# A change to a kernel

A Trainium2 kernel in raw Bass. Each change is traced through the code before it is run; then its result is given, and at the end why.

## The inputs

The reference program's inputs, by name, type and shape:

~~~text
x: float32 [2, 256, 256]
ctx_1024: float32 [2, 4096, 256]
mask_1x1xSxS2_bk1: bool [1, 1, 256, 4096]
L0_xattn_w_q: float32 [256, 256]
L0_xattn_b_q: float32 [256]
L0_xattn_w_k: float32 [256, 256]
L0_xattn_b_k: float32 [256]
L0_xattn_w_v: float32 [256, 256]
L0_xattn_b_v: float32 [256]
L0_xattn_w_o: float32 [256, 256]
L0_xattn_b_o: float32 [256]
L0_attn_Wq: float32 [256, 256]
L0_attn_Wk: float32 [256, 256]
L0_attn_Wv: float32 [512, 256]
L0_attn_Wg: float32 [512, 256]
L0_attn_Wo: float32 [256, 512]
L0_attn_gnorm_w: float32 [128]
L0_ffn_gate_w: float32 [256, 8]
L0_ffn_gate_b: float32 [8]
L0_ffn_expert_w: float32 [8, 256, 256]
L0_ffn_expert_b: float32 [8, 256]
~~~

## The kernel

This version passes the check below. Parts that the changes do not touch are left out, as marked.

~~~python
from contextlib import ExitStack, contextmanager
import numpy as np
import concourse.bass as bass
from concourse import mybir
F32 = mybir.dt.float32
BF16 = mybir.dt.bfloat16
I32 = mybir.dt.int32
F32R = mybir.dt.float32r
U8 = mybir.dt.uint8
U16 = mybir.dt.uint16
ALU = mybir.AluOpType
ACT = mybir.ActivationFunctionType
AXX = mybir.AxisListType.X
AXXY = mybir.AxisListType.XY
P = 128
NB = 2
NQ = 256
D = 256
# ... lines 19 to 21 left out
QT = NQ // P
TT = NB * QT
KIN = D // P
KB = 7
CH = KB * P
HC = CH // 2
G = 4
# ... lines 29 to 31 left out
PADV = 32
# ... lines 33 to 40 left out
MROW = NPROD * DK
COLS = 32
KROWS = MROW + 4
# ... lines 44 to 49 left out
NE = 8
# ... lines 51 to 85 left out
    GENERAL_RING += [("m", m) for m in TILES_AT[n_]]
A0, QB, S0, OB, XB = 0, 2, 4, 6, 7
XN_BANKS = (XB, S0)
XB_USES = [("rows", 0)]
for n_ in range(NU):
    XB_USES += [("out", OUT_AT[n_])] if n_ in OUT_AT else []
    XB_USES += [("rows", ROWS_AT[n_])] if n_ in ROWS_AT else []
XB_USES += [("out", STAGES - 1)]
XB_AT = {what: n for n, what in enumerate(XB_USES)}
# ... lines 95 to 104 stand in the diff
       "prob_ready": 2 * NU, "prob_used": NU, "outT_ready": STAGES, "out_turned": STAGES, "scaled": STAGES,
       "combined": STAGES, "hide_ready": 1, "pad_taken": 1, "masks_loaded": 32, "ctx_loaded0": 16, "ctx_loaded1": 16,
       "mrows_loaded0": 8 * STAGES, "mrows_loaded1": 8 * STAGES,
       "k_stacked0": 96, "k_stacked1": 96, "k_stacked2": 96, "k_stacked3": 96,
       "dve_chain": DVE_CHAIN}
LOOP_ONLY = ("diff_ready", "alpha_ready", "scaled", "hide_ready", "pad_taken", "masks_loaded")
TURNS = [("at", 0), ("at", 1), ("n2", 0), ("n2", 1), ("at", 2), ("at", 3), ("qk", 0), ("n2", 2), ("qk", 1),
         ("n2", 3), ("qk", 2), ("qk", 3), ("y", 0), ("y", 1), ("n3", 0), ("n3", 1),
         ("y", 2), ("y", 3), ("w", 0), ("n3", 2), ("n3", 3), ("w", 2)]
# ... lines 114 to 117 left out
TB, SIDE = 0, 2
AT_BANKS = (0, 1, 5, 6)
TWO_BANKS = 6
def turn_bank(kind, t):
    n = TURN_AT[kind, t]
    return OTHER_BANK.get((kind, t), TB) if n >= TWO_BANKS else n % 2
def side_bank(kind, t):
    return {("ro", 1): RET_BANKS[0], ("ro", 3): RET_BANKS[3]}.get((kind, t), SIDE)
PAIR_BANKS = (5, 6, 1, 7)
LONE = 4
RET_BANKS = (1, 7, 3, 4)
OTHER_BANK = {("y", 1): RET_BANKS[1], ("n3", 1): RET_BANKS[1], ("y", 3): RET_BANKS[2], ("n3", 3): RET_BANKS[2]}
def ret_place(t, h):
    first = (t % QT * 2 + h % 2) * RDV
    return RET_BANKS[t // QT * 2 + h // 2], slice(first, first + RDV)
class Chunk:
    def __init__(self, sems, it, loop):
        self.sems, self.it, self.loop = sems, it, loop
# ... lines 136 to 165 left out
def build(nc, a):
    with ExitStack() as ctx:
        place = {}
        def sb(name, shape, dt=F32):
            place[name] = nc.sbuf_base
            return ctx.enter_context(nc.sbuf_tensor(name, shape, dt))
# ... lines 172 to 178 left out
        x_in = sb("x_in", [P, TT, D])
        xbo = sb("xbo", [P, TT, D])
        xn = sb("xn", [P, TT, D])
        xnT = sb("xnT", [P, KIN, TT * P])
        wq = sb("wq", [P, KIN, D])
        wk = sb("wk", [P, KIN, D])
        wv = sb("wv", [P, KIN, D])
        wo = sb("wo", [P, KIN, D])
        bq = sb("bq", [P, KIN])
        bq4 = sb("bq4", [P, KIN])
        bk = sb("bk", [P, KIN])
        bv = sb("bv", [P, KIN])
        bo_row = sb("bo_row", [P, D])
        w_late = sb("w_late", [P, KIN * (2 * D + 2 * NV) + (NV // P) * D])
        gn = sb("gn", [P, 1])
        rope = sb("rope", [P, 2, QT, RDK // 2])
# ... lines 195 to 201 stand in the diff
        signs = sb("signs", [P, 2], BF16)
        minus = sb("minus", [P, 1])
        limit = sb("limit", [1, 1])
        early_sums = sb("early_sums", [P, 3])
        odd_row = sb("odd_row", [1, 512])
        any_odd = sb("any_odd", [1, 1])
        flags = sb("flags", [P, NBLK])
        wnd = sb("wnd", [1, 12, NCH])
        first_of = sb("first_of", [1, NCH])
# ... lines 211 to 218 left out
        x1 = mask_room[:, 0:TT * D].rearrange("p (t c) -> p t c", t=TT)
        x2 = mask_room[:, TT * D:2 * TT * D].rearrange("p (t c) -> p t c", t=TT)
# ... lines 221 to 239 left out
        mpart = sb("mpart", [P, 2, QT, 4, G], BF16)
        mrows = sb("mrows", [4 * G, 2, NQ], BF16)
        acc = sb("acc", [P, STAGES, TILES, E1])
        rsum = sb("rsum", [P, STAGES, TILES])
        stats = sb("stats", [P, TT, 6])
        moments = sb("moments", [P, TT, 2])
        glog = sb("glog", [P, TT, NE])
        gexp = sb("gexp", [P, TT, NE])
        nwts = sb("nwts", [P, TT, NE])
# ... lines 249 to 255 stand in the diff
        kpart_room = kpart[:, :, :, :].rearrange("p f c k -> p (f c k)")
        qparts = [room[:, 0:3 * TT * P // 2].bitcast(BF16).rearrange("p (c t) -> p c t", c=3)
                  for room in (xbo[:, :, :].rearrange("p t c -> p (t c)"), acc[:, :, :, :].rearrange("p s i e -> p (s i e)"))]
        q_rest = prob[:, :, :].rearrange("p a b -> p (a b)")[:, (PROBS - 2) * 2 * NQ:].rearrange("p (n q) -> p n q", n=NB * KIN)
        w_ret = w_late[:, 0:KIN * (2 * D + 2 * NV)].rearrange("p (c n) -> p c n", c=KIN)
        w_reto = w_late[:, KIN * (2 * D + 2 * NV):].rearrange("p (c n) -> p c n", c=NV // P)
        half = NKEY // 4
        sums = w_late[:, 0:half].bitcast(U16)
        sums2 = w_late[:, half:half + half // 2].bitcast(U16)
# ... lines 265 to 273 left out
        w_exp = [ctx_room[:, 0:NE * D].rearrange("p (e n) -> p e n", e=NE),
                 kpart_room[:, 0:2 * NE * D].bitcast(F32).rearrange("p (e n) -> p e n", e=NE)]
        ret_cols = KIN * (2 * D + 2 * NV)
        ret_high = sb_over("kstack", 0, "ret_high", [P, KIN, 2 * D + 2 * NV])
        ret_low = sb_over("w_late", 0, "ret_low", [P, KIN, 2 * D + 2 * NV])
        exp_high = sb_over("kstack", 4 * ret_cols, "exp_high", [P, KIN, NE, D])
        exp_low = [sb_over(of, 0, f"exp_low_{of}", [P, NE, D]) for of in ("ctxT", "kpart")]
        gate_parts = sb("gate_parts", [P, KIN, 2, NE], F32R)
# ... lines 282 to 296 left out
        at_tok = late2[:, 0:TT * D].rearrange("p (t c) -> p t c", t=TT)
        y_tok = late2[:, 1024:1024 + TT * NV].rearrange("p (t c) -> p t c", t=TT)
        bank = ctx.enter_context(nc.psum_tensor("bank", [P, 8, 512], F32))
        xbank_b = bank[:, XB, :].bitcast(BF16)
        names = """rows_of_one rows_begun rows_copied x_loaded x_second index_loaded wk_loaded wq_loaded wv_loaded w_loaded wo_loaded late_loaded const_ready ident_ready ones_ready
# ... lines 302 to 305 left out
            sq_ready y_ready var_ready root_ready side_ready side_taken neg_max exp_ready w_ready pair_ready pair_read
            dve_post out_written settled windows_added ret_loaded experts_loaded split high_taken""".split()
# ... lines 308 to 326 left out
        def _(sp):
            def load_x(b, loaded):
                tiles = slice(QT * b, QT * b + QT)
# ... lines 330 to 334 left out
            load_ctx(0, slice(0, HC), s["ctx_half"])
            load_x(0, s["x_loaded"])
            load_ctx(0, slice(HC, CH), only["ctx_loaded0"])
# ... lines 338 to 347 left out
            def stack_edges(n, loaded):
                b, f = divmod(n, KIN)
                sp.dma_start(kstack[MROW:KROWS, b, f * HF:(f + 1) * HF, :], edge[:, :].unsqueeze(1).to_broadcast([KROWS - MROW, HF, CH])
# ... lines 351 to 360 left out
            def load_rows(c, st):
                b, g = divmod(st, NG)
                sp.wait_ge(*c.at("mrows_ready", st + 1))
                sp.dma_start(qstack[MROW:KROWS, G * g:G * g + G, b, :], mrows[:, st % 2, :]).then_inc(c[f"mrows_loaded{st % 2}"], 16)
            def late_weights():
                sp.dma_start(w_ret[:, :, :], a["w_ret"].rearrange("(c p) n -> p c n", p=P)).then_inc(s["ret_loaded"], 16)
                sp.dma_start(w_reto[:, :, :], a["w_reto"].rearrange("(c p) n -> p c n", p=P)).then_inc(s["late_loaded"], 16)
            def late_constants():
                sp.dma_start(bo_row[:, :], a["bo"].rearrange("(a n) -> a n", a=1).to_broadcast([P, D])).then_inc(s["w_loaded"], 16)
# ... lines 370 to 376 stand in the diff
                sp.dma_start(gb_row[:, :], a["gb"].rearrange("(a n) -> a n", a=1).to_broadcast([P, NE])).then_inc(s["late_loaded"], 16)
            def late_experts():
                sp.dma_start(w_exp[0], a["w_exp"][:, 0:P, :].rearrange("e p n -> p e n")).then_inc(s["experts_loaded"], 16)
                sp.dma_start(w_exp[1], a["w_exp"][:, P:2 * P, :].rearrange("e p n -> p e n")).then_inc(s["experts_loaded"], 16)
            def write_out():
                for t in range(TT):
                    sp.wait_ge(s["pair_read"], NE * (t + 1))
                    sp.wait_ge(s["side_taken"], SIDE_AT["bias", t // QT] + 1)
                    sp.dma_start(a["out"][t * P:(t + 1) * P, :], x_in[:, t, :]).then_inc(s["out_written"], 16)
# ... lines 386 to 398 left out
            load_ctx(1, slice(0, CH), only["ctx_loaded1"])
# ... lines 400 to 457 left out
        def _(pool):
# ... lines 459 to 468 left out
            pool.memset(edge[0:1, :], 0.0).then_inc(s["edge_ready"], 1)
            pool.wait_ge(s["edge_ready"], 2)
            pool.memset(kstack[MROW:KROWS, 0, 0:HF, :].rearrange("r h k -> r (h k)").bitcast(F32), TWO_ONES).then_inc(s["ones_ready"], 1)
            pool.wait_ge(s["ones_ready"], 1)
            def root(n, width, first=0):
                pool.wait_ge(s["var_ready"], n + 1)
                some = slice(first, first + width)
                pool.tensor_tensor(nw[:, 3, some], nw[:, 0, some], halves[:, 0:width], ALU.pow).then_inc(s["root_ready"], 1)
            def late_roots():
# ... lines 478 to 483 stand in the diff
            root(1, QT)
            pool.wait_ge(s["xn_ready"], TT)
            def scan():
                for t in range(QT):
                    pool.wait_ge(mask_loaded[t], 16)
                pool.tensor_copy(shown_late[:, :, :], mask_all[:, :, (FIRST + 1) * P:NKEY]).then_inc(s["odd_ready"], 1)
                pool.tensor_copy(hidden_early[:, :], mask_all[:, 1, EARLY // 2:EARLY]).then_inc(s["odd_ready"], 1)
            def keys_cut(c, n):
                f = n % KIN
# ... lines 493 to 504 left out
                pool.tensor_tensor(full, full, kpart[:, f, 0, :], ALU.subtract).then_inc(c["k_rest"], 1)
# ... lines 506 to 512 left out
                pool.tensor_tensor(kpart[:, f, 2, :], full, kpart[:, f, 1, :], ALU.subtract).then_inc(c["k_cut"], 1)
            def queries_cut(n):
# ... lines 515 to 519 left out
                pool.tensor_tensor(full, full, part[:, 0, :], ALU.subtract).then_inc(s["q_rest_mid"], 1)
# ... lines 521 to 523 left out
                pool.tensor_tensor(part[:, 2, :], full, part[:, 1, :], ALU.subtract).then_inc(s["q_cut"], 1)
# ... lines 525 to 536 left out
            def hide_all(c):
# ... lines 538 to 542 left out
                for kt in range(KB):
                    keys = slice(kt * P, (kt + 1) * P)
                    if kt < W0_OWN:
                        pool.tensor_scalar(hide_q[:, :, keys], mask_q[:, :, keys], HIDDEN, None, ALU.mult)
                        ins = pool.tensor_scalar(hide_k[:, kt, :], mask_k[:, kt, :], HIDDEN, None, ALU.mult)
                    else:
                        pool.tensor_scalar(hide_q[:, :, keys], mask_q[:, :, keys], pad[:, 0:1], HIDDEN, ALU.add, ALU.mult)
                        ins = pool.tensor_scalar(hide_k[:, kt, :], mask_k[:, kt, :], pad[:, 0:1], HIDDEN, ALU.add, ALU.mult)
# ... lines 551 to 559 left out
            def split_late(after):
                pool.wait_ge(s["ret_loaded"], 16)
                pool.tensor_copy(ret_high[:, :, :], w_ret[:, :, :]).then_inc(s["split"], 1)
                pool.wait_ge(s["split"], 1)
                def ret_rest(c):
                    pool.tensor_tensor(ret_low[:, c, :], w_ret[:, c, :], ret_high[:, c, :].bitcast(F32), ALU.subtract).then_inc(s["split"], 1)
                def exp_whole(c):
                    pool.tensor_copy(exp_high[:, c, :, :], w_exp[c]).then_inc(s["split"], 1)
                    pool.wait_ge(s["split"], SPLIT_EXPERT[c])
                def exp_rest(c, i):
                    some = slice(i * NE // 2, (i + 1) * NE // 2)
                    pool.tensor_tensor(exp_low[c][:, some, :], w_exp[c][:, some, :], exp_high[:, c, some, :].bitcast(F32), ALU.subtract
                                       ).then_inc(s["split"], 1)
# ... lines 573 to 575 left out
                pool.wait_ge(s["late_loaded"], 16 * LATE_LOADS)
                pool.tensor_copy(gate_parts[:, :, 0, :], w_gate[:, :, :]).then_inc(s["split"], 1)
                pool.wait_ge(s["split"], SPLIT_RET + 1)
                pool.tensor_tensor(gate_parts[:, :, 1, :], w_gate[:, :, :], gate_parts[:, :, 0, :].bitcast(F32), ALU.subtract).then_inc(s["split"], 1)
                pool.wait_ge(s["experts_loaded"], 32)
                exp_whole(0)
                exp_rest(0, 0)
                after(1)
                exp_rest(0, 1)
                exp_whole(1)
# ... lines 586 to 591 stand in the diff
                else:
                    pool.wait_ge(s["at_ready"], QT)
            with pool.If(fast > 0):
                pool.wait_ge(s["q_cut"], 3)
                pool.wait_ge(*only.at("max_cut", 2))
                keys_cut(only, 2)
                pool.wait_ge(*only.at("max_cut", 3))
                keys_cut(only, 3)
                pool.wait_ge(*only.at("max_cut", 4))
                stream_and_bias()
# ... lines 602 to 604 left out
            with pool.If(fast < 1):
# ... lines 606 to 613 left out
                with each_window(pool, count) as c:
# ... lines 615 to 617 left out
                    for st in range(STAGES):
                        pool.wait_ge(*c.at("alpha_ready", st + 1))
                        settle(pool)
                        pool.tensor_tensor(acc[:, st, :, :], acc[:, st, :, :],
                                           alpha[:, st % 4, :].unsqueeze(2).to_broadcast([P, TILES, E1]), ALU.mult).then_inc(c["scaled"], 1)
# ... lines 623 to 627 left out
        def _(pe):
# ... lines 629 to 633 left out
            def turn_first(b):
# ... lines 635 to 638 left out
                for t in range(QT):
                    pe.wait_ge(s["xn_ready"], QT * b + t + 1)
                    for f in range(KIN):
                        mm = pe.transpose(bank[:, XN_BANKS[b], f * NQ + t * P:f * NQ + (t + 1) * P], xn[:, QT * b + t, f * P:(f + 1) * P], ident[:, :])
                mm.then_inc(s["xnT_ready"], 1)
            def queries(n):
# ... lines 645 to 649 left out
                for i in range(KIN):
                    mm = pe.matmul(out, wq[:, i, f * P:(f + 1) * P], xnT[:, i, b * NQ:(b + 1) * NQ], start=(i == 0), stop=(i == KIN - 1),
                                   skip_group_check=True)
                mm.then_inc(s["q_ready"], 1)
# ... lines 654 to 666 left out
            def keys_half(c, n, h, rows=range(KIN)):
# ... lines 668 to 674 left out
                for i in rows:
                    mm = pe.matmul(bank[:, c.key_banks(n) + h, 0:HC], wk[:, i, f * P:(f + 1) * P], ctxT[:, b, i, h * HC:(h + 1) * HC],
                                   start=(i == 0), stop=(i == KIN - 1), skip_group_check=True)
                if KIN - 1 in rows:
                    mm.then_inc(c["k_ready"], 1)
# ... lines 680 to 684 left out
            def value_blocks(c, b, blocks, out):
                for k in blocks:
                    for i in range(KIN):
                        mm = pe.matmul(out[:, (k - blocks[0]) * D:(k - blocks[0] + 1) * D], ctxT[:, b, i, k * P:(k + 1) * P], wv[:, i, :],
                                       start=(i == 0), stop=(i == KIN - 1))
                mm.then_inc(c["v_ready"], 1)
# ... lines 691 to 699 left out
            def max_tile(c, m):
# ... lines 701 to 720 left out
                for half_ in range(2):
                    out = bank[:, pair + half_, 0:HC]
                    if not c.loop:
                        for j4 in range(0, P, COLS):
                            mm = pe.matmul(out[j4:j4 + COLS, :], qstack[0:MROW + 1, h, b, qt * P + j4:qt * P + j4 + COLS],
                                           kstack[0:MROW + 1, b, h, half_ * HC:(half_ + 1) * HC], start=True, stop=True,
                                           tile_position=(0, j4), skip_group_check=True)
                    else:
                        pe.matmul(out, qstack[0:MROW + 1, h, b, qt * P:(qt + 1) * P], kstack[0:MROW + 1, b, h, half_ * HC:(half_ + 1) * HC],
                                  start=True, stop=False, skip_group_check=True)
                        mm = pe.matmul(out, identb[:, :], hide_q[:, qt, half_ * HC:(half_ + 1) * HC], start=False, stop=True, skip_group_check=True)
                mm.then_inc(c["max_ready"], 1)
# ... lines 733 to 739 left out
            def turn_rows(c, st):
                pe.wait_ge(*c.at("max_cut", st + 1))
                take_last_bank(c, "rows", st)
                for qt in range(QT):
                    mm = pe.transpose(xbank_b[0:4 * G, qt * P:(qt + 1) * P],
                                      mpart[:, st % 2, qt, :, :].rearrange("p c h -> p (c h)"), identb[:, :])
                mm.then_inc(c["rows_turned"], 1)
            def first_rows():
# ... lines 748 to 751 left out
                for half_, where in enumerate((XB, OB)):
                    for hh in range(2):
                        for qt in range(QT):
                            mm = pe.matmul(bank[MROW:KROWS, where, hh * NQ + qt * P:hh * NQ + (qt + 1) * P],
                                           mpart[:, 0, qt, :, 2 * half_ + hh], identb[:, :], start=True, stop=True,
                                           tile_position=(0, MROW), skip_group_check=True)
                    mm.then_inc(only["rows_turned"] if half_ else s["rows_begun"], 1)
            def straight_rows(st):
                pe.wait_ge(*only.at("max_cut", st + 1))
                take_last_bank(only, "rows", st)
                for j in range(G):
                    for qt in range(QT):
                        mm = pe.transpose(xbank_b[MROW:KROWS, j * NQ + qt * P:j * NQ + (qt + 1) * P], mpart[:, st % 2, qt, :, j], identb[:, :],
                                          tile_position=(0, MROW))
                mm.then_inc(only["rows_turned"], 1)
            def turn_outputs(c, st):
                pe.wait_ge(*c.at("outT_ready", st + 1))
                take_last_bank(c, "out", st)
                for qt in range(QT):
                    mm = pe.transpose(bank[:, XB, qt * P:(qt + 1) * P], outT[:, st % 2, qt * P:(qt + 1) * P], ident[:, :])
                mm.then_inc(c["out_turned"], 1)
            def scores(c, u, jj):
# ... lines 774 to 787 left out
                for hh in range(2):
                    h = G * g + 2 * jj + hh
                    if not c.loop:
                        for j4 in range(0, P, COLS):
                            mm = pe.matmul(out[j4:j4 + COLS, hh * NQ:(hh + 1) * NQ], kstack[0:KROWS, b, h, kt * P + j4:kt * P + j4 + COLS],
                                           qstack[0:KROWS, h, b, :], start=True, stop=True, tile_position=(0, j4), skip_group_check=True)
                        continue
                    pe.matmul(out[:, hh * NQ:(hh + 1) * NQ], kstack[0:KROWS, b, h, kt * P:(kt + 1) * P], qstack[0:KROWS, h, b, :],
                              start=(hh == 0), stop=False, skip_group_check=True)
                if c.loop:
                    mm = pe.matmul(out, identb[:, :], hide_k[:, kt, :].unsqueeze(1).to_broadcast([P, 2, NQ]),
                                   start=False, stop=True, skip_group_check=True)
                mm.then_inc(c["score_ready"], 1)
            def weighted(c, u):
# ... lines 802 to 806 left out
                for j in range(G):
                    e = (G * g + j) * E1
                    mm = pe.matmul(bank[32 * j:32 * j + PADV, OB, 0:NQ], vals[:, b, kt, e:e + PADV],
                                   prob[:, (2 * u + j // 2) % PROBS, (j % 2) * NQ:(j % 2 + 1) * NQ], start=(kt == 0), stop=(kt == KB - 1),
                                   tile_position=(0, 32 * j), skip_group_check=True)
                mm.then_inc(c["prob_used"], 1)
# ... lines 813 to 847 left out
            def turn(kind, t, out, src, blocks, width=P):
                assert TURNS[len(turns)] == (kind, t)
                before = len(turns) - 1 if len(turns) < TWO_BANKS or (kind, t) in OTHER_BANK else len(turns)
                if before > 0:
                    pe.wait_ge(s["turn_taken"], before)
                for f in range(blocks):
                    mm = pe.transpose(out[:, f * P:(f + 1) * P], src[:, f * width:(f + 1) * width], ident[:, :])
                mm.then_inc(s["turned"], 1)
                turns.append((kind, t))
# ... lines 857 to 864 left out
            def attention_out(t):
                pe.wait_ge(s["wo_loaded"], 32)
                taken("at", t)
                for c in range(KIN):
                    mm = pe.matmul(bank[:, AT_BANKS[t], 0:D], xnT[:, c, t * P:(t + 1) * P], wo[:, c, :], start=(c == 0), stop=(c == KIN - 1))
                mm.then_inc(s["o_ready"], 1)
            def turn_at(t):
                pe.wait_ge(s["at_ready"], t + 1)
                turn("at", t, bank[:, turn_bank("at", t), :], at_tok[:, t, :], KIN)
            def turn_xn(kind, t):
                pe.wait_ge(s[kind + "_ready"], t + 1)
                turn(kind, t, bank[:, turn_bank(kind, t), :], xn[:, t, :], KIN)
            def project_ret(t, m, halves=(0, 1)):
# ... lines 878 to 880 left out
                cols = slice(m * 512, (m + 1) * 512)
# ... lines 882 to 885 left out
                for c in halves:
                    mm = pe.matmul(bank[:, 2 + m, :], xn_low[:, c, t * P:(t + 1) * P], ret_high[:, c, cols], start=False, stop=(c == KIN - 1))
                if KIN - 1 in halves:
                    mm.then_inc(s["proj_ready"], 1)
            def turn_first_half():
                pe.wait_ge(s["late_loaded"], 16 * LATE_LOADS)
                pe.wait_ge(s["split"], SPLIT_RET)
# ... lines 893 to 907 left out
            def tail_of_all(c):
                def turn_qk(t):
                    pe.wait_ge(s["rope_ready"], t + 1)
                    turn("qk", t, bank[:, TB, :], qk_rot[:, t % 2, :], 4)
# ... lines 912 to 948 left out
                def ret_values(r):
# ... lines 950 to 954 left out
                    cols = slice(h * RDV, (h + 1) * RDV)
# ... lines 956 to 958 left out
                    pe.matmul(early, w[:, 0:P], v_tok[:, 2 * b, cols], start=True, stop=True, skip_group_check=True)
                    pe.matmul(late_, w[:, P:2 * P], v_tok[:, 2 * b, cols], start=True, stop=False, skip_group_check=True)
                    pe.matmul(late_, w[:, 2 * P:3 * P], v_tok[:, 2 * b + 1, cols],
                              start=False, stop=True, skip_group_check=True).then_inc(s["ret_ready"], 1)
# ... lines 963 to 973 left out
                def retention_out(t):
# ... lines 975 to 977 left out
                    for c in range(4):
                        mm = pe.matmul(out[:, 0:D], yT[:, c, t * P:(t + 1) * P], w_reto[:, c, :], start=(c == 0), stop=(c == 3))
                    mm.then_inc(s["side_ready"], 1)
                def turn_y(t):
                    pe.wait_ge(s["y_ready"], RH * QT * (t // QT) + (RH if t % QT == 0 else RH * QT) + (RH // 2 if t % QT == 0 else 0))
                    turn("y", t, bank[:, turn_bank("y", t), :], y_tok[:, t, :], 4)
                def logits(t):
                    pe.wait_ge(s["split"], SPLIT_ALL)
                    taken("n3", t)
                    out = side("logit", t)
                    for c in range(KIN):
                        both = gate_parts[:, c, :, :].rearrange("p i e -> p (i e)")
                        for i, part in enumerate((xn_high, xn_low)):
                            mm = pe.matmul(out[:, 0:2 * NE], part[:, c, t * P:(t + 1) * P], both, start=(c == i == 0), stop=(c == i == KIN - 1))
                    mm.then_inc(s["side_ready"], 1)
                def split_product(out, t, c, experts):
                    high, low = xn_high[:, c, t * P:(t + 1) * P], xn_low[:, c, t * P:(t + 1) * P]
                    pe.matmul(out, high, exp_high[:, c, experts, :], start=(c == 0), stop=False, skip_group_check=True)
                    pe.matmul(out, high, exp_low[c][:, experts, :], start=False, stop=False, skip_group_check=True)
                    return pe.matmul(out, low, exp_high[:, c, experts, :], start=False, stop=(c == KIN - 1), skip_group_check=True)
                def pair(t, pr, halves=(0, 1)):
                    m = t * (NE // 2) + pr
                    if m >= len(PAIR_BANKS) and 0 in halves:
                        pe.wait_ge(s["pair_read"], 2 * (m - len(PAIR_BANKS) + 1))
                    for c in halves:
                        mm = split_product(bank[:, PAIR_BANKS[m % 4], :], t, c, slice(2 * pr, 2 * pr + 2))
                    if KIN - 1 in halves:
                        mm.then_inc(s["pair_ready"], 1)
                def last_four():
                    for i in range(LONE):
                        m = (TT * NE - LONE) // 2 + i
                        pe.wait_ge(s["pair_read"], 2 * (m - len(PAIR_BANKS) + 1))
                        for c in range(KIN):
                            mm = split_product(bank[:, PAIR_BANKS[m % 4], 0:D], TT - 1, c, slice(NE - LONE + i, NE - LONE + i + 1))
# ... lines 1012 to 1023 stand in the diff
                ret_scores(RH + 1)
                turn_y(1)
                retention_out(0)
                retention_out(1)
                ret_values(RH)
                ret_scores(RH + 2)
                ret_scores(RH + 3)
                ret_values(RH + 1)
                ret_values(RH + 2)
# ... lines 1033 to 1065 left out
            def odd_late():
# ... lines 1067 to 1069 left out
                for i in range(2 * LATE // ODD_LATE):
                    pe.matmul(bank[0:1, OB, 0:ODD_LATE], signs[:, 0:1], shown[:, i * ODD_LATE:(i + 1) * ODD_LATE],
                              start=(i == 0), stop=(i == 2 * LATE // ODD_LATE - 1), skip_group_check=True)
            def odd_early():
                pe.wait_ge(s["odd_ready"], 2)
                for i in range(EARLY // 2 // ODD_EARLY):
                    pe.matmul(bank[0:1, OB, ODD_LATE:ODD_ALL], signs[:, 1:2], hidden_early[:, i * ODD_EARLY:(i + 1) * ODD_EARLY],
                              start=(i == 0), stop=(i == EARLY // 2 // ODD_EARLY - 1), skip_group_check=True)
            def odd_sums():
                pe.wait_ge(s["early_summed"], 2)
                pe.wait_ge(s["uneven"], 1)
                pe.matmul(bank[0:1, OB, ODD_ALL:ODD_SUMS], minus[:, :], early_sums[:, :], start=True, stop=True,
                          skip_group_check=True).then_inc(s["odd_summed"], 1)
# ... lines 1083 to 1152 left out
        def _(act):
# ... lines 1154 to 1161 left out
            def first_row():
# ... lines 1163 to 1167 left out
                act.dma_start(kstack[MROW:MROW + 1, 0, 0:HF, :], edge[0:1, :].unsqueeze(1).to_broadcast([1, HF, CH])).then_inc(only["k_stacked0"], 16)
# ... lines 1169 to 1202 left out
            def values_out(c, n):
# ... lines 1204 to 1210 left out
                act.copy(vals[:, b, blocks[0]:blocks[0] + nk, 0:NH * E1].rearrange("p k (h e) -> p k h e", e=E1)[:, :, :, 0:DK],
                         src[:, 0:nk * D].rearrange("p (k h d) -> p k h d", k=nk, h=NH)).then_inc(c["v_evac"], 1)
# ... lines 1213 to 1266 left out
            def take_turn(kind, t, out, src, **how):
                assert TURNS[len(takes)] == (kind, t)
                act.wait_ge(s["turned"], len(takes) + 1)
                act.activation(out, src, ACT.Identity if "bias" in how else ACT.Copy, **how).then_inc(s["turn_taken"], 1)
                takes.append((kind, t))
            def take_xn(kind, t):
                assert TURNS[len(takes)] == (kind, t)
                act.wait_ge(s["turned"], len(takes) + 1)
                act.copy(xn_high[:, :, t * P:(t + 1) * P], bank[:, turn_bank(kind, t), 0:D].rearrange("p (f q) -> p f q", f=KIN)
                         ).then_inc(s["high_taken"], 1)
                takes.append((kind, t))
            def take_at(t):
                act.wait_ge(s["turned"], TURN_AT["at", t] + 1)
                act.activation(xnT[:, 0, t * P:(t + 1) * P], bank[:, turn_bank("at", t), 0:P], ACT.Identity, bias=bv[:, 0:1])
                take_turn("at", t, xnT[:, 1, t * P:(t + 1) * P], bank[:, turn_bank("at", t), P:2 * P], bias=bv[:, 1:2])
            def tail_of_all():
# ... lines 1283 to 1290 left out
                def take_qk(t):
                    take_turn("qk", t, qkT[:, :, t * P:(t + 1) * P], bank[:, TB, :].rearrange("p (f q) -> p f q", f=4))
# ... lines 1293 to 1295 left out
                        act.wait_ge(s["sq_ready"], QT * (2 * two + 2))
                    for t in range(QT * b, QT * b + QT):
                        for h in range(2 * two, 2 * two + 2):
                            where, cols = ret_place(t, h)
                            act.activation(squares[:, t % 2, h * RDV:(h + 1) * RDV], bank[:, where, cols],
                                           ACT.Square, accum_out=sumsq[:, t, h:h + 1]).then_inc(s["sq_ready"], 1)
                def take_y(t):
                    take_turn("y", t, yT[:, :, t * P:(t + 1) * P], bank[:, turn_bank("y", t), :].rearrange("p (f q) -> p f q", f=4), scale=gn[:, 0:1])
                def gate_exp(t):
                    act.wait_ge(s["neg_max"], t // QT + 1)
# ... lines 1306 to 1312 stand in the diff
                    if t:
                        take_qk(t - 1)
                    take_v(t)
                    if t:
                        take_xn("n2", t + 1)
                    gate(t)
                take_qk(TT - 2)
                squares_of(0, 0)
                squares_of(0, 1)
                take_v(TT - 1)
                take_qk(TT - 1)
                gate(TT - 1)
                act.wait_ge(s["late_loaded"], 16 * LATE_LOADS)
# ... lines 1326 to 1398 left out
        def _(dve):
# ... lines 1400 to 1407 left out
            def post(ins, wait=True):
                then("dve_post", ins, wait)
# ... lines 1410 to 1415 left out
            def normalize(which, src, tiles, done, between=(), scale=1.0):
# ... lines 1417 to 1419 left out
                dve.tensor_scalar(nw[:, 0, 0:m], moments[:, t0:t0 + m, 1], scale ** -2, EPS * scale ** -2, ALU.mult, ALU.add).then_inc(s["var_ready"], 1)
                rsqrt(between)
                for t in tiles:
                    dve.tensor_scalar(xn[:, t, :], src[:, t, :], moments[:, t, 0:1], nw[:, 3, t - t0:t - t0 + 1],
                                      ALU.subtract, ALU.mult).then_inc(s[done], 1)
# ... lines 1425 to 1438 left out
            def first_rest(h):
                part = slice(h * HC, (h + 1) * HC)
# ... lines 1441 to 1445 left out
                return dve.scalar_tensor_tensor(rest[:, part], bank[:, only.key_banks(0) + h, 0:HC], bk[:, 0:1], kpart[:, 0, 0, part], ALU.add, ALU.subtract)
# ... lines 1447 to 1451 left out
            dve.tensor_tensor(kpart[:, 0, 2, :], rest, kpart[:, 0, 1, :], ALU.subtract).then_inc(only["first_k_cut"], 1)
            part = qparts[0][:, :, 0:NQ]
            dve.wait_ge(s["q0_hi"], 1)
            dve.scalar_tensor_tensor(q_rest[:, 0, :], bank[:, QB, 0:NQ], bq4[:, 0:1], part[:, 0, :], ALU.add, ALU.subtract).then_inc(s["q0_taken"], 1)
# ... lines 1456 to 1458 left out
            dve.tensor_tensor(part[:, 2, :], q_rest[:, 0, :], part[:, 1, :], ALU.subtract).then_inc(s["q0_cut"], 1)
            first_layernorm(1)
            dve.wait_ge(s["first_row"], 2)
            dve.scalar_tensor_tensor(early_sums[:, 2:3], hidden_from[:, :], float(NQ), hidden_from[:, :], ALU.subtract, ALU.mult).then_inc(s["uneven"], 1)
# ... lines 1463 to 1479 left out
            def list_windows():
# ... lines 1481 to 1488 left out
                pre(dve.tensor_scalar(code[:, 0, :], index[:, :], float(KB), float(W0_OWN + 1 - KB), ALU.mult, ALU.add))
# ... lines 1490 to 1495 left out
                pre(dve.tensor_tensor(wnd[:, 1, :], wnd[:, 7, :], starts, ALU.mult))
                pre(dve.tensor_reduce(first_of[:, 0:1], wnd[:, 1, :], AXX, ALU.max))
                pre(dve.tensor_reduce(wnd[:, 11, 0:1], wnd[:, 7, :], AXX, ALU.add))
                pre(dve.tensor_scalar(wnd[:, 11, 1:2], wnd[:, 11, 0:1], 1.0, 0.0, ALU.subtract, ALU.max))
                dve.tensor_scalar(n_windows[:, :], wnd[:, 11, 0:1], 1.0, None, ALU.max).then_inc(s["more_ready"], 1)
                dve.scalar_tensor_tensor(pad_row[:, :], index[:, :], wnd[:, 11, 1:2], wnd[:, 7, 0:1].to_broadcast([1, NCH]),
                                         ALU.is_equal, ALU.mult).then_inc(s["sums_ready"], 1)
                for r in range(1, NCH):
                    pre(dve.scalar_tensor_tensor(wnd[:, 1 + r, :], wnd[:, r, :], first_of[:, r - 1:r], wnd[:, r, :], ALU.is_lt, ALU.mult))
                    pre(dve.tensor_reduce(first_of[:, r:r + 1], wnd[:, 1 + r, :], AXX, ALU.max))
                dve.wait_ge(s["more_ready"], 1)
                dve.tensor_scalar(chunk_list[:, :], first_of[:, :], 1.0, 0.0, ALU.subtract, ALU.max).then_inc(s["more_ready"], 1)
# ... lines 1508 to 1525 left out
            def new_maximum(c, st):
                mp = mpart[:, st % 2, :, :, :]
                if c.loop:
# ... lines 1529 to 1532 left out
                    dve.tensor_tensor(mdiff[:, st % 2, :], mnew[:, :], mrun[:, st, :], ALU.subtract).then_inc(c["diff_ready"], 1)
# ... lines 1534 to 1539 left out
                link(c, dve.tensor_tensor(mrest[:, :, :], mv, mp[:, :, 1, :], ALU.subtract), wait=False)
                link(c, dve.tensor_tensor(mp[:, :, 2, :], mv, mp[:, :, 1, :], ALU.subtract))
                dve.tensor_tensor(mp[:, :, 3, :], mrest[:, :, :], mp[:, :, 2, :], ALU.subtract).then_inc(c["max_cut"], 1)
# ... lines 1543 to 1578 left out
            def tokens_of(b, members):
                groups, first = slice(members[0], members[-1] + 1), members[0] - b * NG
                post(dve.reciprocal(rsum[:, groups, :], acc[:, groups, :, DK]))
                for qt in range(QT):
                    av = acc[:, groups, qt * G:(qt + 1) * G, 0:DK]
                    rv = rsum[:, groups, qt * G:(qt + 1) * G].unsqueeze(3).to_broadcast([P, len(members), G, DK])
                    out = at_tok[:, b * QT + qt, :].rearrange("p (g h d) -> p g h d", g=NG, h=G)[:, first:first + len(members)]
                    ins = dve.tensor_tensor(out, av, rv, ALU.mult)
# ... lines 1587 to 1597 left out
            def take_stream():
                for t in range(QT):
                    dve.wait_ge(s["turned"], TURN_AT["n2", t] + 1)
                    dve.tensor_copy(xn_high[:, :, t * P:(t + 1) * P], bank[:, turn_bank("n2", t), 0:D].rearrange("p (f q) -> p f q", f=KIN)
                                    ).then_inc(s["high_taken"], 1)
                    take_low("n2", t)
            def take_low(kind, t):
                n = t + 1 + (TT if kind == "n3" else 0)
                dve.wait_ge(s["high_taken"], n)
                dve.tensor_tensor(xn_low[:, :, t * P:(t + 1) * P], bank[:, turn_bank(kind, t), 0:D].rearrange("p (f q) -> p f q", f=KIN),
                                  xn_high[:, :, t * P:(t + 1) * P].bitcast(F32), ALU.subtract).then_inc(s["turn_taken"], 1)
            def first_stream(b):
                dve.wait_ge(s["xbo_ready"], TT)
                for t in range(QT * b, QT * b + QT):
                    dve.wait_ge(s["o_ready"], t + 1)
                    dve.tensor_tensor(x1[:, t, :], bank[:, AT_BANKS[t], 0:D], xbo[:, t, :], ALU.add).then_inc(s["x1_taken"], 1)
                dve.wait_ge(s["x1_taken"], QT * (b + 1))
            def tail_of_all(begun):
                tokens_of(1, range(2 * NG - 1 if begun else NG, 2 * NG))
                dve.wait_ge(s["late_loaded"], 16 * LATE_LOADS)
                HP = 2 * RH
                def rope_products(t):
                    dve.wait_ge(s["proj_ready"], 3 * t + 1)
                    qk = bank[:, 2, :].rearrange("p (h e) -> p h e", e=RDK // 2)
                    co, si = (rope[:, i, t % 2, :].unsqueeze(1).to_broadcast([P, 2 * HP, RDK // 2]) for i in (0, 1))
                    xc, xs = (ropes[:, i, :].rearrange("p (h e) -> p h e", e=RDK // 2) for i in (0, 1))
                    post(dve.tensor_tensor(xc, qk, co, ALU.mult))
                    dve.tensor_tensor(xs, qk, si, ALU.mult).then_inc(s["rope_read"], 1)
# ... lines 1626 to 1629 left out
                def rope_first(t):
                    if t >= 2:
                        dve.wait_ge(s["turned"], TURN_AT["qk", t - 2] + 1)
                    post(dve.tensor_tensor(rotated(t)[:, :, 0, :], c4[:, :, 0, :], s4[:, :, 1, :], ALU.subtract), False)
                def rope_second(t):
                    dve.tensor_tensor(rotated(t)[:, :, 1, :], c4[:, :, 1, :], s4[:, :, 0, :], ALU.add).then_inc(s["rope_ready"], 1)
                def gate_product(t):
                    dve.wait_ge(s["tanh_ready"], t + 1)
                    dve.scalar_tensor_tensor(gated[:, t, :], tanh_g[:, t % 2, :], 1.0, bank[:, 4, :], ALU.add, ALU.mult).then_inc(s["gated_ready"], 1)
# ... lines 1639 to 1649 left out
                def decay_weights(r):
# ... lines 1651 to 1653 left out
                    dve.tensor_tensor(attn[:, r % 2, :], bank[:, 5 + r % 2, 0:3 * P], decay[:, r % RH, :], ALU.mult).then_inc(s["att_done"], 1)
                four = QT * RH // 2
                def variances(b):
                    for two in range(2):
                        dve.wait_ge(s["sq_ready"], QT * RH * b + four * (two + 1))
                        sums = sumsq[:, QT * b:QT * (b + 1), 2 * two:2 * two + 2]
                        dve.tensor_scalar(nw[:, 0, four * two:four * (two + 1)].rearrange("p (t h) -> p t h", t=QT), sums,
                                          4.0 / RDV, 4.0 * EPS, ALU.mult, ALU.add).then_inc(s["var_ready"], 1)
                def norm_and_gate(b):
                    tiles = range(QT * b, QT * b + QT)
                    dve.wait_ge(s["gated_ready"], tiles[-1] + 1)
                    for two in range(2):
                        rsqrt()
                        for t in tiles:
                            for h in range(2 * two, 2 * two + 2):
                                where, src = ret_place(t, h)
                                cols = slice(h * RDV, (h + 1) * RDV)
                                i = four * two + t % QT * 2 + h % 2
                                dve.scalar_tensor_tensor(y_tok[:, t, cols], bank[:, where, src], nw[:, 3, i:i + 1],
                                                         gated[:, t, cols], ALU.mult, ALU.mult).then_inc(s["y_ready"], 1)
                def second_stream(b, between=(), amid=lambda: None):
                    tiles = range(QT * b, QT * b + QT)
                    for t in tiles:
# ... lines 1677 to 1680 left out
                        dve.tensor_tensor(x2[:, t, :], bank[:, side_bank("ro", t), 0:D], x1[:, t, :], ALU.add).then_inc(s["side_taken"], 1)
# ... lines 1682 to 1684 left out
                def gate_logits(b):
                    tiles = range(QT * b, QT * b + QT)
                    both = slice(QT * b, QT * b + QT)
                    for t in tiles:
                        n_ = SIDE_AT["logit", t] + 1
                        dve.wait_ge(s["side_ready"], n_)
                        post(dve.tensor_tensor(glog[:, t, :], bank[:, SIDE, 0:NE], gb_row[:, :], ALU.add))
                        dve.tensor_tensor(glog[:, t, :], bank[:, SIDE, NE:2 * NE], glog[:, t, :], ALU.add).then_inc(s["side_taken"], 1)
                    dve.wait_ge(s["side_taken"], n_)
                    dve.tensor_reduce(gmax[:, both], glog[:, both, :], AXX, ALU.max, negate=True).then_inc(s["neg_max"], 1)
                def gate_weights(b):
                    both = slice(QT * b, QT * b + QT)
                    def wide(i):
                        return gw1[:, i, :].unsqueeze(2).to_broadcast([P, QT, NE])
                    dve.wait_ge(s["exp_ready"], QT * (b + 1))
                    post(dve.reciprocal(gw1[:, 0, :], gsum[:, both]))
                    post(dve.tensor_tensor(glog[:, both, :], gexp[:, both, :], wide(0), ALU.mult))
                    post(dve.scalar_tensor_tensor(gexp[:, both, :], glog[:, both, :], 0.1, glog[:, both, :], ALU.is_ge, ALU.mult))
# ... lines 1703 to 1710 stand in the diff
                        lone = t * NE + e >= TT * NE - LONE
                        if lone:
                            m = (TT * NE - LONE) // 2 + t * NE + e - (TT * NE - LONE)
                        dve.wait_ge(s["pair_ready"], m + 1)
                        half_ = 0 if lone else e % 2
                        src = bank[:, PAIR_BANKS[m % 4], half_ * D:(half_ + 1) * D]
                        dve.scalar_tensor_tensor(x_in[:, t, :], src, nwts[:, t, e:e + 1], x_in[:, t, :] if e else x2[:, t, :], ALU.mult, ALU.add).then_inc(s["pair_read"], 1)
                        dve.wait_ge(s["pair_read"], t * NE + e + 1)
                def add_biases(b):
                    n_ = SIDE_AT["bias", b] + 1
                    both = x_in[:, QT * b:QT * (b + 1), :].rearrange("p t c -> p (t c)")
                    dve.wait_ge(s["side_ready"], n_)
                    dve.tensor_tensor(both, both, bank[:, SIDE, :], ALU.add).then_inc(s["side_taken"], 1)
# ... lines 1724 to 1733 left out
                dve.wait_ge(s["rope_ready"], TT)
                gate_product(TT - 1)
                decay_weights(RH)
                decay_weights(RH + 1)
                second_stream(0, [lambda: decay_weights(RH + 2)])
                decay_weights(RH + 3)
                take_low("n3", 0)
                take_low("n3", 1)
                variances(1)
# ... lines 1743 to 1748 stand in the diff
                add_experts(1, range(2, 4))
                take_low("n3", 2)
                add_experts(1, range(4, 5))
                take_low("n3", 3)
                add_experts(1, range(5, 7))
# ... lines 1754 to 1760 stand in the diff
            for m in range(FIRST_TILES):
                take_maximum(only, m)
            fast = is_fast(dve)
            with dve.If(fast > 0):
                steps(only)
                tail_of_all(True)
            count["dve_post"] = 0
            count["roots"] = NB
            with dve.If(fast < 1):
# ... lines 1770 to 1801 left out
def kernel(**inputs):
# ... lines 1803 to 1806 left out
    arrays = {
        "x": g["x"].reshape(NB * NQ, D),
# ... lines 1809 to 1816 left out
        "w_exp": g["L0_ffn_expert_w"], "b_exp": g["L0_ffn_expert_b"],
# ... lines 1818 to 1825 left out
    args["out"] = nc.dram_tensor("out_x", (NB * NQ, D), F32, kind="ExternalOutput").ap()
    build(nc, args)
    r = run(nc, [{f"in_{k}": v for k, v in arrays.items()}], core_ids=[0])
    return r.results[0]["out_x"].reshape(NB, NQ, D)
~~~

## The check

Each version is built for the chip and then run in the instruction-level simulator with its race detector on. The run must end, and the outputs must be finite and agree with the reference within bounds. A version can fail by a data race, a semaphore race, a deadlock, NaN or inf, wrong values, a read of memory that it has not written, or a refusal by the build. The simulator fills memory that was never written with NaN and refuses most reads of bytes that still belong to an earlier tile.

## Change 1, to the kernel above

~~~diff
--- before.py
+++ after.py
@@ -95,10 +95,11 @@
 LAST_STEPS = NU - 10
 assert LAST_STEPS > max(TILE_STEP)
 DVE_CHAIN = 5 * STAGES
-LATE_LOADS = 7
+LATE_LOADS = 9
+BROWS, BLOW = 40, 32
 SPLIT_RET = 3
 SPLIT_EXPERT = (6, 9)
-SPLIT_ALL = 11
+SPLIT_ALL = 14
 PER = {"k_ready": 8, "k_hi": 4, "k_rest": 4, "k_taken": 4, "k_mid": 4, "k_cut": 4, "v_ready": NVP + 2, "v_evac": NVP + 2,
        "max_ready": NT, "max_read": NT, "diff_ready": STAGES,
        "max_cut": STAGES, "alpha_ready": STAGES, "rows_turned": STAGES, "mrows_ready": STAGES, "score_ready": 2 * NU,
@@ -195,7 +196,7 @@
         decay = sb("decay", [P, RH, 3 * P])
         w_gate = sb("w_gate", [P, KIN, NE])
         gb_row = sb("gb_row", [P, NE])
-        b_exp = sb("b_exp", [NE, D])
+        b_exp = sb("b_exp", [BROWS, D])
         index = sb("index", [1, NCH])
         code = sb("code", [1, 2, NCH])
         blocks = sb("blocks", [P, NBLK])
@@ -249,7 +250,9 @@
         gmax = sb("gmax", [P, TT])
         gsum = sb("gsum", [P, TT])
         gw1 = sb("gw1", [P, 4, QT])
-        wT = sb("wT", [NE, TT, P])
+        wT = sb("wT", [BROWS, TT, P], F32R)
+        b_parts = sb("b_parts", [BROWS, D], F32R)
+        w_parts = sb("w_parts", [P, TT, BROWS], F32R)
         nw = sb("nw", [P, 4, QT * RH])
         halves = sb("halves", [P, QT * RH])
         sumsq = sb("sumsq", [P, TT, RH])
@@ -370,7 +373,8 @@
                 sp.dma_start(wo[:, :, :], a["wo"].rearrange("(c p) n -> p c n", p=P)).then_inc(s["wo_loaded"], 16)
                 sp.dma_start(bv[:, :], a["bv"]).then_inc(s["wo_loaded"], 16)
                 sp.dma_start(w_gate[:, :, :], a["w_gate"].rearrange("(c p) n -> p c n", p=P)).then_inc(s["late_loaded"], 16)
-                sp.dma_start(b_exp[:, :], a["b_exp"]).then_inc(s["late_loaded"], 16)
+                for row in (0, NE, BLOW):
+                    sp.dma_start(b_exp[row:row + NE, :], a["b_exp"]).then_inc(s["late_loaded"], 16)
                 sp.dma_start(rope[:, :, :, :], a["rope"]).then_inc(s["late_loaded"], 16)
                 sp.dma_start(decay[:, :, :], a["decay"]).then_inc(s["late_loaded"], 16)
                 sp.dma_start(gn[:, :], a["gn"].rearrange("(p a) -> p a", a=1)).then_inc(s["late_loaded"], 16)
@@ -478,6 +482,8 @@
                 four = QT * RH // 2
                 for n, (width, first) in enumerate(((QT, 0), (QT, 0), (four, 0), (four, four), (QT, 0), (four, 0), (four, four), (QT, 0))):
                     root(NB + n, width, first)
+            pool.memset(b_parts[:, :], 0.0)
+            pool.memset(w_parts[:, :, :], 0.0)
             pool.memset(halves[:, :], -0.5).then_inc(s["root_ready"], 1)
             pool.wait_ge(s["root_ready"], 1)
             root(0, QT)
@@ -586,6 +592,10 @@
                 exp_rest(1, 0)
                 after(2)
                 exp_rest(1, 1)
+                pool.tensor_copy(b_parts[0:2 * NE, :], b_exp[0:2 * NE, :]).then_inc(s["split"], 1)
+                pool.tensor_copy(b_parts[BLOW:BROWS, :], b_exp[BLOW:BROWS, :]).then_inc(s["split"], 1)
+                pool.wait_ge(s["split"], SPLIT_ALL - 1)
+                pool.tensor_tensor(b_parts[BLOW:BROWS, :], b_exp[BLOW:BROWS, :], b_parts[BLOW:BROWS, :].bitcast(F32), ALU.subtract).then_inc(s["split"], 1)
             def between_cuts(i):
                 if i < 2:
                     pool.wait_ge(*only.at("max_cut", 6 + i))
@@ -1012,12 +1022,12 @@
                         mm.then_inc(s["pair_ready"], 1)
                 def turn_weights(t):
                     pe.wait_ge(s["w_ready"], t // QT + 1)
-                    turn("w", t, bank[0:NE, TB, :], nwts[:, t:t + QT, :].rearrange("p t e -> p (t e)"), QT, NE)
+                    turn("w", t, bank[0:BROWS, TB, :], w_parts[:, t:t + QT, :].bitcast(F32).rearrange("p t e -> p (t e)"), QT, BROWS)
                 def biases(b):
                     taken("w", QT * b)
                     out = side("bias", b)
                     for i in range(QT):
-                        mm = pe.matmul(out[:, i * D:(i + 1) * D], wT[:, QT * b + i, :], b_exp[:, :], start=True, stop=True, skip_group_check=True)
+                        mm = pe.matmul(out[:, i * D:(i + 1) * D], wT[:, QT * b + i, :], b_parts[:, :], start=True, stop=True, skip_group_check=True)
                     mm.then_inc(s["side_ready"], 1)
                 turn_y(0)
                 ret_scores(RH)
@@ -1306,7 +1316,7 @@
                     act.activation(gexp[:, t, :], glog[:, t, :], ACT.Exp, bias=gmax[:, t:t + 1], accum_out=gsum[:, t:t + 1]).then_inc(s["exp_ready"], 1)
                 def take_weights(t):
                     n = QT
-                    take_turn("w", t, wT[:, t:t + n, :], bank[0:NE, TB, 0:n * P].rearrange("e (t q) -> e t q", t=n))
+                    take_turn("w", t, wT[:, t:t + n, :], bank[0:BROWS, TB, 0:n * P].rearrange("e (t q) -> e t q", t=n))
                 take_at(2)
                 take_at(3)
                 for t in range(TT - 1):
@@ -1703,8 +1713,14 @@
                     post(dve.tensor_reduce(gw1[:, 1, :], gexp[:, both, :], AXX, ALU.add))
                     post(dve.scalar_tensor_tensor(gw1[:, 2, :], gw1[:, 1, :], 0.0, gw1[:, 1, :], ALU.is_equal, ALU.add))
                     post(dve.reciprocal(gw1[:, 3, :], gw1[:, 2, :]))
-                    dve.tensor_tensor(nwts[:, both, :], gexp[:, both, :], wide(3), ALU.mult).then_inc(s["w_ready"], 1)
-                    dve.wait_ge(s["w_ready"], b + 1)
+                    post(dve.tensor_tensor(nwts[:, both, :], gexp[:, both, :], wide(3), ALU.mult))
+                def weight_parts(b):
+                    both = slice(QT * b, QT * b + QT)
+                    high = w_parts[:, both, :].rearrange("p t (i e) -> p t i e", e=NE)[:, :, 0::BLOW // NE, :]
+                    some = nwts[:, both, :].unsqueeze(2).to_broadcast([P, QT, 2, NE])
+                    post(dve.tensor_copy(high, some))
+                    dve.tensor_tensor(w_parts[:, both, NE:2 * NE], nwts[:, both, :], w_parts[:, both, 0:NE].bitcast(F32), ALU.subtract
+                                      ).then_inc(s["w_ready"], 1)
                 def add_experts(t, experts):
                     for e in experts:
                         m = t * (NE // 2) + e // 2
@@ -1743,6 +1759,7 @@
                 gate_logits(0)
                 norm_and_gate(1)
                 gate_weights(0)
+                weight_parts(0)
                 add_experts(0, range(0, 6))
                 second_stream(1, [lambda e=e: add_experts(1, [e]) for e in (0, 1)], lambda: add_experts(0, range(6, NE)))
                 add_biases(0)
@@ -1754,7 +1771,9 @@
                 gate_logits(1)
                 add_experts(1, range(7, NE))
                 gate_weights(1)
-                add_experts(2, range(NE))
+                add_experts(2, range(0, 2))
+                weight_parts(1)
+                add_experts(2, range(2, NE))
                 add_experts(3, range(0, 1))
                 add_biases(1)
                 add_experts(3, range(1, NE))
~~~

### Trace

1. Hunks in order.
 - Constants: LATE_LOADS 7→9, SPLIT_ALL 11→14, new BROWS=40 and BLOW=32.
 - `b_exp` grows from 8 to 40 rows.
 - `wT` becomes [40,4,128] F32R, with new `b_parts` [40,256] F32R and `w_parts` [128,4,40] F32R.
 - SP: three loads of `b_exp` at rows 0, 8 and 32 on `late_loaded`.
 - Pool: two memsets before the one of `halves`.
 - Pool: two copies, a wait at 13 and a subtract on `split`.
 - PE: `turn_weights` turns 40-wide blocks into `bank[0:40, 0, :]`, and `biases` multiplies `wT` by `b_parts`.
 - ACT: `take_weights` reads 40 rows.
 - DVE: `gate_weights` ends in `post`, and a new `weight_parts` increments `w_ready`.
 - DVE order: `weight_parts(0)` follows `gate_weights(0)`, and `weight_parts(1)` stands after experts 0 and 1 of tile 2.

2. Does `late_loaded` reach the new constant? The increments are w_reto 1, w_gate 1, b_exp 3, rope 1, decay 1, gn 1 and gb_row 1, which makes 9. Every printed wait asks for 16*9 = 144, the whole total, so no partial count is mistaken for particular data. The count agrees.

3. Does `split` reach 14, and is 13 the right wait? `ret_high` gives 1 and two `ret_rest` give 3, which is SPLIT_RET. The gate copy gives 4 and its rest 5. `exp_whole(0)` gives 6, two rests give 8, `exp_whole(1)` gives 9 and its two rests give 11. The two `b_parts` copies give 12 and 13. `pool.wait_ge(s["split"], SPLIT_ALL - 1)` therefore waits for both copies before the subtract reads `b_parts[32:40]`, and the subtract gives 14. `SPLIT_EXPERT` at 6 and 9 is untouched. No wait on another engine was added on this path, so the later value of `SPLIT_ALL` delays PE without making a cycle.

4. Are unwritten bytes of `b_exp` read? Loads cover rows 0..7, 8..15 and 32..39. Pool reads 0:16 and 32:40 only, after the wait for 144. Rows 16..31 of `b_exp` stay unwritten and are never an operand. The copies start at partitions 0 and 32 in SBUF, legal for Pool. The subtract works in place, element on element, within the same partitions.

5. Is all of `b_parts` defined for the matmul? The memset zeroes 40 rows; rows 0..15 become the rounded bias and rows 32..39 the remainder. Rows 16..31 stay zero. The memsets carry no increment of their own. The next Pool instruction, the memset of `halves`, increments `root_ready`, and Pool waits for 1. The Trainium skill's PSUM page calls the GpSimd queue strict FIFO, while the GPSIMD page warns that consecutive Pool instructions are no barrier between cores. Each core, however, serves its own partitions in order, and the increment of `halves` comes only when all eight cores have finished it; a core finishes its share of the two earlier memsets first. `halves` spans 128 partitions, so the increment covers both memsets.

6. Is the `w_parts` memset ordered before DVE's writes? DVE consumes roots through `rsqrt`, whose body is left out, but `normalize` reads `nw[:, 3, ...]`, written by Pool in `root` only after that `root_ready` wait. DVE must have observed a later Pool completion well before `weight_parts(0)`. This closes.

7. Does the strided view hit the right columns? 40 columns split into i=5, e=8; `0::4` takes i=0 and 4, that is columns 0..7 and 32..39. `some` is [128,2,2,8], the same shape. The subtract writes columns 8..15 as nwts minus columns 0..7. Columns 16..31 are zero. The sum of products is high·high (0..7), low·high (8..15) and high·low (32..39); only low·low is missing. The values come out close to fp32.

8. Are same-engine reads on DVE guarded? The Vector page of the Trainium skill says the DRAIN does not make a read-after-write safe. The final product is now `post(dve.tensor_tensor(nwts...))` with the default wait=True, replacing the removed `dve.wait_ge(s["w_ready"], b + 1)`. The copy in `weight_parts` is also posted and waited for before its high columns are read. `add_experts` reads `nwts` after the post. The removed wait thus has a substitute, provided `then` waits as its argument says; that body is left out.

9. Turning: tile pair 0 gives source width 2*40=80; f=0 reads 0:40 and f=1 reads 40:80. Each block writes [40,128] at columns 0 and 128 of bank 0. The bitcast to F32 matches the fp32 `ident`. PE waits `w_ready` ≥ 1 or 2, incremented after the last `w_parts` write. ACT reads 40 rows by 256 columns after `turned`, all written, and stores `wT` as F32R. The partition start is 0 on both sides.

10. Biases: contraction 40, 128 stationary columns, 256 moving columns, both operands F32R. Outputs are columns 0:256 and 256:512 of bank 2. Each is one start/stop product, so the second clearing bits harms nothing. `taken("w", ...)` covers `wT`. For `b_parts`, the weights of batch b derive from `logits(t)`, which waits for `split` ≥ 14 on PE itself. The new data is complete first.

11. Can delaying `weight_parts(1)` deadlock? DVE first runs experts 0 and 1 of tile 2, which need m=8, `pair_ready` ≥ 9. PE's `pair(2,0)` waits `pair_read` ≥ 2*(8-4+1)=10, met during tile 1. If PE ran `turn_weights(2)` before `pair(2,0)`, the two would wait on each other. The call order lies in lines 1033 to 1065, left out. The printed DVE order needs bias 1 only after expert 0 of tile 3, which leaves PE room to turn after the tile 2 pairs. No printed line shows the cycle.

12. Space: `wT` keeps 2048 bytes per partition and `b_exp` 1024, since rows do not add bytes. `b_parts` adds 1024 and `w_parts` 640, 1664 in all. The total cannot be formed. The F32R memset writes SBUF only; the Trainium skill does not say that it is disallowed.

13. Weighing: counts, shapes, zero fill and reads on DVE all close. The riskiest new access is PE's read of `w_parts` and `b_parts` including their padding, closed by the memsets ahead of `root_ready` and by `SPLIT_ALL` at 14. Remaining doubt is the unseen PE order around `turn_weights(2)` and the builder's view of an F32R memset. The forecast is a pass.

Verdict before the run: it passes the check (chance of passing: 80 in 100).

### Result

The version was refused by the build.

~~~text
AssertionError: memset: ap has dtype dt.float32r, which MEMSET cannot write (the compiler back end fails NEFF generation with NCC_IXCG864, an ISA check); memset a float32 bitcast of the access pattern instead, ap.bitcast(dt.float32), which fills it with the constant's float32 bits (a float32r matmul truncates the low 12 mantissa bits of whatever the tile holds)
  line 1846, in kernel: build(nc, args)
  line 461, in build: @block.gpsimd
  line 485, in _: pool.memset(b_parts[:, :], 0.0)
~~~

## Trying a fix

The build stops at `pool.memset(b_parts[:, :], 0.0)`, line 485: the access pattern has dtype float32r, which MEMSET cannot write. The change declares both `b_parts` and `w_parts` as `F32R` and clears them on Pool with their own dtype, so it set the fault off in both added memsets; the message names only the first, because the build ends there. Step 12 took the F32R memset as harmless since it writes SBUF, and step 13 left it as a doubt. A repair can write the same zero bytes through a float32 view. The tiles stay `F32R`, because the copies round into them, and `biases` multiplies with `b_parts`. The bits of 0.0 are all zero, so the truncation that the message mentions changes nothing. Both memsets take the bitcast.

~~~diff
--- before.py
+++ after.py
@@ -483,6 +483,6 @@
                 for n, (width, first) in enumerate(((QT, 0), (QT, 0), (four, 0), (four, four), (QT, 0), (four, 0), (four, four), (QT, 0))):
                     root(NB + n, width, first)
-            pool.memset(b_parts[:, :], 0.0)
-            pool.memset(w_parts[:, :, :], 0.0)
+            pool.memset(b_parts[:, :].bitcast(F32), 0.0)
+            pool.memset(w_parts[:, :, :].bitcast(F32), 0.0)
             pool.memset(halves[:, :], -0.5).then_inc(s["root_ready"], 1)
             pool.wait_ge(s["root_ready"], 1)
~~~

Both memsets now name a float32 view of the same bytes, so the builder's dtype test should accept them, and order and counts stay as they were. The refusal came early in the build and may have hidden more: the PE order around `turn_weights(2)`, the ordering of the memsets through `root_ready`, and the 40-row F32R product. None of these shows a printed fault, so a pass is more likely than not. Chance of passing: 72 in 100.

The patched version failed with a data race.

~~~text
RaceCondition: Serialization hazard (Pool instruction with Q7 core 2 reading SBUF partitions 32-47 then Pool instruction with Q7 core 0 reading SBUF partitions 32-47): the earlier instruction is Pool instruction #62 and engine Pool is only synchronized with Pool instructions through #60 when the current instruction issues; two Q7 cores both reading, or both writing, the same 16 SBUF partitions at the same time can corrupt data and hang the Pool engine (seen on trn2 hardware). Make the Pool engine wait for the earlier instruction's completion before it issues the current one.
Earlier instruction:
I-520 :  PL TensorTensor wait:S[at_ready]>=2 out=[dt.float32r@exp_low_kpart_53_set+1024:[[2048, 128], [1, 1024]]] in=[dt.float32@kpart_set+1024:[[2688, 128], [1, 1024]], dt.float32@exp_high_51_set+3072:[[4096, 128], [1, 1024]]] op=AluOpType.subtract  update:S[split]++1
Current instruction:
[cut]
~~~

### A second try, on top of the first

The first fault is gone: the build accepts both memsets, and a hazard it hid now shows. Pool #62 (I-520) is `exp_rest(1, 1)`: its operands at `+1024` start at partition 0 and span 128, so core 2 reads partitions 32-47. The current instruction is cut; by the code it is the added copy of `b_exp[BLOW:BROWS, :]`. Cores count from the operand's start partition, 32, so core 0 reads 32-47. Pool is synchronized only through #60, because nothing waits before the two copies. `split` stands at 11 after `exp_rest(1, 1)`, so a wait for `SPLIT_ALL - 3` there closes it. The subtract at partition 32 sets up the same clash with the next full-height Pool instruction, so a wait for `SPLIT_ALL` follows it. The copy of rows 0:16 starts at 0 and needs none.

~~~diff
--- before.py
+++ after.py
@@ -593,8 +593,10 @@
                 after(2)
                 exp_rest(1, 1)
+                pool.wait_ge(s["split"], SPLIT_ALL - 3)
                 pool.tensor_copy(b_parts[0:2 * NE, :], b_exp[0:2 * NE, :]).then_inc(s["split"], 1)
                 pool.tensor_copy(b_parts[BLOW:BROWS, :], b_exp[BLOW:BROWS, :]).then_inc(s["split"], 1)
                 pool.wait_ge(s["split"], SPLIT_ALL - 1)
                 pool.tensor_tensor(b_parts[BLOW:BROWS, :], b_exp[BLOW:BROWS, :], b_parts[BLOW:BROWS, :].bitcast(F32), ALU.subtract).then_inc(s["split"], 1)
+                pool.wait_ge(s["split"], SPLIT_ALL)
             def between_cuts(i):
                 if i < 2:
~~~

Eleven increments precede the first wait and fourteen the last, all by earlier Pool instructions, so neither wait can block on another engine. With the existing wait at 13, every Pool instruction that starts at partition 32 is fenced on both sides. SBUF space is settled, since the build finished. What remains is the PE order around `turn_weights(2)`, the memsets seen by DVE and PE through other semaphores, and the 40-row product's values. A pass is likely. Chance of passing: 77 in 100.

The patched version passed the check.

The run confirms both `.bitcast(F32)` memsets and the ordering as a whole; the patched version was not run on a chip. It cures both faults for the check. The first wait also holds the copy of rows 0:16, which by the try's own words "needs none", a little more order than needed. The final wait guards the `tensor_tensor` in `root`, reached through a call in left-out lines, and was not tested alone. "operands at `+1024`" fits two; `exp_high` is at `+3072`.

## Why change 1 failed

Two rules decide. The first message gives one: MEMSET takes no float32r access pattern. Before the change the printed float32r writes were copies and subtracts. The second message gives the other: two Q7 cores must not both read, or both write, the same 16 partitions at once. Cores are counted from the operand's start partition, so a start at 32 shifts them. Before the change, the printed Pool instructions of `split_late` all started at partition 0.

On a chip. The build refuses this version, so no program exists and nothing reaches a chip.

The trace in hindsight. Step 12 went wrong in resting on "The F32R memset writes SBUF only". The sentence is true, but it settles where the bytes go, not what the instruction may write. Step 13 counted the "zero fill" among what closes, named "the builder's view of an F32R memset" as a doubt, and forecast a pass. Step 5 visited both memsets for order and coverage and never set their dtype beside the instruction.

Step 4 passed over the second fault: "The copies start at partitions 0 and 32 in SBUF, legal for Pool." A legal start is not a safe neighbour. Step 3 found the wait at 13 before the subtract but did not ask what stood before the copy at partition 32 or after the subtract. The first try's forecast missed it too.

The printed code gave a cue for each. The memset of `kstack` goes through `.bitcast(F32)`, and no printed memset that had passed wrote an F32R tile. `BLOW` is 32, while `exp_rest(1, 1)` just before it spans all 128 partitions.

The counts of 9 loads and 14 `split` increments, the column split, the 1664 added bytes and the `pair_read` value of 10 hold on a recount.

To carry over. When a change zero-fills a new float32r tile, check the dtype of the access pattern that each memset writes: MEMSET refuses float32r, and a float32 bitcast fills the same zeros. When a Pool operand starts above partition 0, count the Q7 cores from that start and put a completion wait or an explicit drain between it and any earlier or later Pool instruction in which a different core also reads, or also writes, the same 16 partitions, unless a wait or a drain already orders the two.
